# A change to a kernel

A Trainium2 kernel in Tile for eight cores. Each change is traced through the code before it is run; then its result is given, and at the end why.

## The inputs

From the reference program:

~~~python
kernel_name = 'mk_sandwich_d1_jaxref_r8_28b76e'
_drawn_inputs = setup_float32
def setup_float32(seed: int=0):
    np.random.seed(seed)
    _w = jnp.asarray
    def _L0_attn_setup():
        import jax, jax.numpy as jnp
        import numpy as np
        N_HEAD = 32
        ROPE_BASE = 10000.0
        def _rope_cos_sin(T, n_elem, dtype):
            theta = 1.0 / ROPE_BASE ** (jnp.arange(0, n_elem, 2, dtype=dtype) / n_elem)
            seq_idx = jnp.arange(T, dtype=dtype)
            idx_theta = jnp.outer(seq_idx, theta)
            idx_theta2 = jnp.concatenate([idx_theta, idx_theta], axis=-1)
            return (jnp.cos(idx_theta2), jnp.sin(idx_theta2))
        def _apply_rope(x, cos, sin):
            d2 = x.shape[-1] // 2
            rot = jnp.concatenate([-x[..., d2:], x[..., :d2]], axis=-1)
            return x * cos + rot * sin
        key = jax.random.key(0)
        k1, k2, k3, k4 = jax.random.split(key, 4)
        B, T, C = (1, 256, 512)
        s_in = 1.0 / np.sqrt(C)
        return {'x': jax.random.normal(k1, (B, T, C), jnp.float32), 'w_attn': jax.random.normal(k2, (3 * C, C), jnp.float32) * s_in, 'w_proj': jax.random.normal(k3, (C, C), jnp.float32) * s_in, 'adapter_wte': jax.random.normal(k4, (10, C), jnp.float32), 'gating': jnp.ones((1,), jnp.float32)}
    _L0_attn_in = _L0_attn_setup()
    def _L0_ffn_setup():
        import jax, jax.numpy as jnp
        import numpy as np
        D = 512
        F = 1376
        B, S = (4, 256)
        key = jax.random.key(0)
        k_x, k_g, k_u, k_d = jax.random.split(key, 4)
        scale = 0.02
        return {'x': jax.random.normal(k_x, (B, S, D), dtype=jnp.float32), 'W_gate': jax.random.normal(k_g, (F, D), dtype=jnp.float32) * scale, 'W_up': jax.random.normal(k_u, (F, D), dtype=jnp.float32) * scale, 'W_down': jax.random.normal(k_d, (D, F), dtype=jnp.float32) * scale}
    _L0_ffn_in = _L0_ffn_setup()
    _d = {'L0_attn_x': _L0_attn_in['x'], 'L0_attn_w_attn': _L0_attn_in['w_attn'], 'L0_attn_w_proj': _L0_attn_in['w_proj'], 'L0_attn_adapter_wte': _L0_attn_in['adapter_wte'], 'L0_attn_gating': _L0_attn_in['gating'], 'L0_ffn_W_gate': _L0_ffn_in['W_gate'], 'L0_ffn_W_up': _L0_ffn_in['W_up'], 'L0_ffn_W_down': _L0_ffn_in['W_down']}
    _x0 = _d['L0_attn_x']
    _d['L0_attn_x'] = jax.random.normal(jax.random.fold_in(jax.random.key(0), 1), (2, 1024, 512), dtype=_x0.dtype)
    del _x0
    return _d
def setup_float32(seed=0):
    import zlib
    import numpy as np
    out = dict(_drawn_inputs(seed))
    spreads = {}
    factors = {}
    for name, (base, spread) in spreads.items():
        noise = np.random.default_rng([zlib.crc32(name.encode()), seed]).standard_normal(out[name].shape)
        drawn = base * np.exp(spread * noise) if base else spread * noise
        out[name] = jnp.asarray(drawn.astype(out[name].dtype))
    for name, factor in factors.items():
        out[name] = (out[name] * factor).astype(out[name].dtype)
    return out
def setup_inputs():
    return {k: jnp.asarray(v).astype(jnp.bfloat16) for k, v in setup_float32(0).items()}
~~~

## The kernel

This version passes the check below.

~~~python
from contextlib import ExitStack
import numpy as np
import ml_dtypes
import concourse.bass as bass
from concourse import mybir
BF = mybir.dt.bfloat16
F32 = mybir.dt.float32
ACTF = mybir.ActivationFunctionType
ALU = mybir.AluOpType
AX = mybir.AxisListType
T = 1024
C = 512
HD = 16
NH = 8
AT = 10
FH = 688
EXCH = [(0, 512), (512, 512)]
GQ = 256
def input_shard_spec():
    return {
        "L0_attn_w_proj": (("core_a", "core_b", "hbm"), None),
        "L0_ffn_W_gate": ("core_a", ("core_b", "hbm")),
        "L0_ffn_W_up": ("core_a", ("core_b", "hbm")),
        "L0_ffn_W_down": (("core_a", "core_b", "hbm"), None),
    }
def _constants():
    bf = ml_dtypes.bfloat16
    theta = 1.0 / 10000.0 ** (np.arange(0, HD, 2, dtype=np.float32) / HD)
    ang = np.outer(np.arange(T, dtype=np.float32), theta)
    ang = np.concatenate([ang, ang], axis=1).T
    cos = np.tile(np.cos(ang), (NH, 1)).astype(bf)
    sin = np.tile(np.sin(ang), (NH, 1)).astype(bf)
    rot = np.zeros((128, 128), np.float32)
    for h in range(NH):
        for d in range(8):
            rot[h * HD + d + 8, h * HD + d] = -1.0
            rot[h * HD + d, h * HD + d + 8] = 1.0
    p = np.arange(128)
    pos = p // HD
    head = 4 * (pos // 2 % 2) + 2 * (pos // 4) + pos % 2
    small = np.zeros((128, 32), np.float32)
    for m in range(4):
        small[:, 24 + m] = pos % 4 == m
    for h in range(NH):
        small[:, 8 + h] = head == h
        small[:80, 16 + h] = p[:80] // AT == h
    small[:, 2] = 1e-5
    small[:, 3] = -0.5
    sq = np.concatenate([np.eye(128), rot], axis=1).astype(bf)
    return np.concatenate([cos, sin], axis=1), sq, small
def kernel(tc, ins, outs):
    nc = tc.nc
    pid = nc.partition_id()
    batch = pid // 4
    hg = pid % 4
    trig_np, sq_np, small_np = _constants()
    trig_d = nc.inline_tensor(trig_np, name="trig")
    sq_d = nc.inline_tensor(sq_np, name="sqc")
    small_d = nc.inline_tensor(small_np, name="smallc")
    x = ins["L0_attn_x"]
    w_attn = ins["L0_attn_w_attn"]
    w_proj = ins["L0_attn_w_proj"]
    wte = ins["L0_attn_adapter_wte"]
    gating = ins["L0_attn_gating"]
    Wg = ins["L0_ffn_W_gate"]
    Wu = ins["L0_ffn_W_up"]
    Wd = ins["L0_ffn_W_down"]
    out = outs[0]
    groups = [list(range(8))]
    V, G, A, PE = nc.vector, nc.gpsimd, nc.scalar, nc.tensor
    ET = mybir.EngineType
    st = ExitStack()
    with st:
        cst = st.enter_context(tc.sbuf_pool(name="cst", bufs=1))
        wk = st.enter_context(tc.sbuf_pool(name="wk", bufs=2))
        pS = st.enter_context(tc.psum_pool(name="pS", bufs=2))
        pY = st.enter_context(tc.psum_pool(name="pY", bufs=1))
        pM = st.enter_context(tc.psum_pool(name="pM", bufs=3))
        st.enter_context(tc.manual_schedule(engines={ET.PE, ET.Activation, ET.DVE, ET.SP, ET.Pool}))
        def ctile(shape, dt, name):
            return cst.tile(shape, dt, name=name)
        xres = [ctile([128, C], BF, f"xres{e}") for e in range(2)]
        def load_x(e, eng):
            eng.dma_start(out=xres[e][:], in_=x[:, bass.ds(pid * 64 + 512 * e, 64), :])
        def load_w(i, eng):
            rows = w_attn[bass.ds(hg * 128 + i * C, 128), :]
            eng.dma_start(out=wat[:, i, :], in_=rows)
        sq = ctile([128, 256], BF, "sq")
        small = ctile([128, 32], F32, "small")
        wat = ctile([128, 3, C], BF, "wat")
        trig = ctile([128, 2, T], BF, "trig")
        trig_src = trig_d[:, :].rearrange("p (a t) -> p a t", a=2)
        wte8 = ctile([80, C], BF, "wte8")
        gt = ctile([80, 1], BF, "gt")
        wpn = ctile([64, C], BF, "wpn")
        wdn = ctile([64, 2 * FH], BF, "wdn")
        wdl = ctile([64, 96], BF, "wdl")
        wgu = ctile([128, 2, 6, 128], BF, "wgu")
        load_x(0, nc.sync)
        nc.scalar.dma_start(out=sq[:], in_=sq_d[:, :])
        load_w(0, nc.scalar)
        load_x(1, nc.sync)
        load_w(1, nc.scalar)
        load_w(2, nc.sync)
        nc.gpsimd.dma_start(out=small[:], in_=small_d[:, :])
        nc.scalar.dma_start(out=trig[:, :, 0:512], in_=trig_src[:, :, 0:512])
        nc.sync.dma_start(out=wpn[:], in_=w_proj[:, :])
        nc.sync.dma_start(out=wdn[:], in_=Wd[:, :])
        nc.sync.dma_start(out=wdl[:].rearrange("p (a f) -> p a f", a=2),
                          in_=Wd[:, :].rearrange("p (a f) -> p a f", a=2)[:, :, 640:688])
        for i, w in enumerate((Wg, Wu)):
            nc.sync.dma_start(out=wgu[:, i, 0:5, :], in_=w[0:640, :].rearrange("(t p) c -> p t c", p=128))
            nc.sync.dma_start(out=wgu[0:48, i, 5, :], in_=w[640:688, :])
        nc.sync.dma_start(out=trig[:, :, 512:T], in_=trig_src[:, :, 512:T])
        nc.gpsimd.dma_start(out=wte8[:], in_=wte[None, :, :].broadcast_to([NH, AT, C]))
        nc.gpsimd.dma_start(out=gt[:], in_=gating[None, :].broadcast_to([80, 1]))
        xTr = [ctile([128, 8, 4, 64], BF, f"xTr{e}") for e in range(2)]
        wpdall = ctile([128, 8, 15, 64], BF, "wpdall")
        wgall = ctile([128, 8, 2, FH], BF, "wgall")
        rcs = [ctile([128, 8, nq // 8], BF, f"rc{e}") for e, (q0, nq) in enumerate(EXCH)]
        oalls = [[ctile([128, 8, C], BF, "oall0")], [ctile([128, 8, 256], BF, f"oall1{k}") for k in range(2)]]
        shared = [t[:] for t in xTr + [wpdall, wgall] + rcs + oalls[0] + oalls[1]]
        cx = st.enter_context(tc.collective(replica_groups=groups, shared_outs=shared, sems=len(shared)))
        sems = dict(zip([ap.tensor.name for ap in shared], cx.sems))
        incs = {}
        def send(dst, dst_ap, src, **pattern):
            k = dst[:].tensor.name
            incs[k] = cx.remote_dma_broadcast_einops(dst_ap, src, remote_sem=sems[k], **pattern)
        def arrive(dst):
            k = dst[:].tensor.name
            cx.wait_inc(sems[k], incs[k], acquire=[dst[:]])
        A2A = dict(rearrange="R p (S t) -> S p R t")
        AG = dict(repeat="R p f -> S p R f")
        ident = sq[:, 0:128]
        rotT = sq[:, 128:256]
        mhalf = small[:, 3:4]
        wm = ctile([128, 256], BF, "wm")
        V.memset(wm[:], 0.0)
        avb = ctile([80, NH, HD + 1], BF, "avb")
        G.memset(avb[:], 0.0)
        zero = wm[:, 0:128]
        va = ctile([128, 8, NH, 32], BF, "va")
        G.memset(va[:], 1.0)
        wpd = ctile([128, 15, 64], BF, "wpd")
        V.memset(wpd[96:128, 14, :], 0.0)
        junk = ctile([128, 8], BF, "junk")
        A.activation(junk[:], wm[:, 0:8], ACTF.Exp)
        ps = pM.tile([128, 256], F32, name="ps_warm", tag="m")
        for i in range(20):
            PE.matmul(ps[:], wm[:, 0:128], wm[:], start=True, stop=True)
        ycur = {0: pY.tile([128, 2, 256], F32, name="y")}
        started = set()
        def warm(k):
            if ycur:
                ((g, y),) = ycur.items()
            else:
                g, y = None, pY.tile([128, 2, 256], F32, name="y")
            for i in range(k):
                PE.matmul(y[:, 0, :], zero, wm[:], start=g not in started, stop=True, skip_group_check=True)
        def rstd_of(rs, var, n, p=128):
            V.tensor_scalar(rs, var, 1e-5, None, ALU.add)
            G.tensor_tensor(rs, rs, mhalf[0:p, :].broadcast_to([p, n]), ALU.pow)
        waT = ctile([128, 3, 4, 128], BF, "waT")
        def attn_weight(i):
            ps = pM.tile([128, 4, 128], BF, name="ps_wa", tag="m")
            for cc in range(4):
                o = ps[:, cc, :]
                if i < 2:
                    o = o.rearrange("p (r h e) -> p h r e", r=2, h=2)
                PE.transpose(o, wat[:, i, cc * 128:(cc + 1) * 128], ident)
            A.copy(waT[:, i, :, :], ps[:])
        xTs = [ctile([128, 2, 4, 4, 64], BF, f"xTs{e}") for e in range(2)]
        qk = ctile([128, 2, T], BF, "qk")
        kT = ctile([128, 4, T], BF, "kT")
        def stat_rows(src, n):
            s6 = wk.tile([128, 6], F32, name="s6", bufs=4)
            mv = wk.tile([128, 2], F32, name="mvt", bufs=4)
            rs = wk.tile([128, 1], F32, name="rst", bufs=4)
            V.bn_stats(s6[0:n, :], src)
            V.bn_aggr(mv[0:n, :], s6[0:n, :])
            rstd_of(rs[0:n, :], mv[0:n, 1:2], 1, n)
            return mv, rs
        def tokens(e, mv, rs):
            xn = wk.tile([128, C], BF, name="xn")
            V.tensor_scalar(xn[:], xres[e][:], mv[:, 0:1], rs[:], ALU.subtract, ALU.mult)
            for b in range(2):
                ps = pM.tile([128, 4, 64], BF, name="ps_xt", tag="m")
                for cc in range(4):
                    PE.transpose(ps[:, cc, :], xn[64 * b:64 * b + 64, cc * 128:(cc + 1) * 128],
                                 ident[64 * b:64 * b + 64, 64 * b:64 * b + 64])
                (A.copy if b else V.tensor_copy)(
                    xTs[e][:, b, :, :, :], ps[:, None, :, :].broadcast_to([128, 4, 4, 64]))
            send(xTr[e], xTr[e][:].rearrange("p r a t -> p r (a t)"), xTs[e][:].rearrange("p b s a t -> p (b s a t)"),
                 **A2A)
        def quarter(qt, act=False):
            copy = A.copy if act else V.tensor_copy
            xr, r0 = xTr[qt // 2], 4 * (qt % 2)
            sl = slice(qt * 256, qt * 256 + 256)
            ps = pM.tile([128, 2, 256], F32, name="ps_qk", tag="m")
            for i in range(2):
                for cc in range(4):
                    PE.matmul(ps[:, i, :], waT[:, i, cc, :], xr[:, r0:r0 + 4, cc, :], start=cc == 0, stop=cc == 3)
                if i == 0 and not act:
                    yield
            yield
            raw = wk.tile([128, 2, 256], BF, name="raw")
            copy(raw[:], ps[:])
            t1 = wk.tile([128, 2, 256], BF, name="t1")
            t2 = wk.tile([128, 2, 256], BF, name="t2")
            V.tensor_tensor(t1[:], raw[:], trig[:, 0:1, sl].broadcast_to([128, 2, 256]), ALU.mult)
            yield
            ps = pM.tile([128, 2, 256], F32, name="ps_rot", tag="m")
            PE.matmul(ps[:].rearrange("p i t -> p (i t)"), rotT, raw[:].rearrange("p i t -> p (i t)"), start=True,
                      stop=True)
            yield
            V.tensor_tensor(t2[:], ps[:], trig[:, 1:2, sl].broadcast_to([128, 2, 256]), ALU.mult)
            V.tensor_tensor(qk[:, :, sl], t1[:], t2[:], ALU.add)
            for m in range(4):
                V.tensor_scalar(kT[:, m, sl], qk[:, 1, sl], small[:, 24 + m:25 + m], None, ALU.mult)
            yield
            ps = pM.tile([128, 2, NH, HD], F32, name="ps_v", tag="m")
            for t in range(2):
                for cc in range(4):
                    for b in range(2):
                        PE.matmul(ps[64 * b:64 * b + 64, t, :, :], xr[:, r0 + 2 * t + b, cc, :], waT[:, 2, cc, :],
                                  start=cc == 0, stop=cc == 3)
            yield
            copy(va[:, qt * 2:qt * 2 + 2, :, 0:HD], ps[:])
            yield
        akb = ctile([128, NH, AT], BF, "akb")
        def adapter():
            wteT = ctile([128, 4, 80], BF, "wteT")
            ps = pM.tile([128, 4, 80], BF, name="ps_wte", tag="m")
            for cc in range(4):
                PE.transpose(ps[:, cc, :], wte8[:, cc * 128:(cc + 1) * 128], ident[0:80, 0:80])
            A.copy(wteT[:], ps[:])
            yield
            hmg = ctile([80, NH], F32, "hmg")
            V.tensor_scalar(hmg[:], small[0:80, 16:24], gt[:], None, ALU.mult)
            V.tensor_copy(avb[:, :, HD], small[0:80, 16:24])
            ps = pM.tile([128, 512], F32, name="ps_ak", tag="m")
            for cc in range(4):
                PE.matmul(ps[:, 0:AT], waT[:, 1, cc, :], wteT[:, cc, 0:AT], start=cc == 0, stop=cc == 3)
            V.tensor_tensor(akb[:], ps[:, None, 0:AT].broadcast_to([128, NH, AT]),
                            small[:, 8:16].unsqueeze(2).broadcast_to([128, NH, AT]), ALU.mult)
            ps = pM.tile([128, 512], F32, name="ps_av", tag="m")
            for cc in range(4):
                PE.matmul(ps[0:80, 0:128], wteT[:, cc, :], waT[:, 2, cc, :], start=cc == 0, stop=cc == 3)
            V.tensor_tensor(avb[:, :, 0:HD], ps[0:80, 0:128].rearrange("p (h d) -> p h d", h=NH),
                            hmg[:].unsqueeze(2).broadcast_to([80, NH, HD]), ALU.mult)
            yield
        wgT = ctile([128, 2, FH], BF, "wgT")
        wgl = ctile([128, 4, 2, 2, 48], BF, "wgl")
        def chunk_in(c):
            if c < 10:
                f0 = (c // 5) * FH + (c % 5) * 128
                return wdn[:, f0:f0 + 128]
            return wdl[:]
        def wpd_part():
            ps = pM.tile([128, 16, 64], BF, name="ps_wpd", tag="m")
            for cc in range(4):
                PE.transpose(ps[:, cc, :], wpn[:, cc * 128:(cc + 1) * 128], ident[0:64, 0:64])
            for c in range(11):
                np_ = 128 if c < 10 else 96
                PE.transpose(ps[0:np_, 4 + c, :], chunk_in(c), ident[0:64, 0:64])
            V.tensor_copy(wpd[:, 0:14, :], ps[:, 0:14, :])
            V.tensor_copy(wpd[0:96, 14, :], ps[0:96, 14, :])
            send(wpdall, wpdall[:].rearrange("p r a b -> p r (a b)"), wpd[:].rearrange("p a b -> p (a b)"), **AG)
        def wgu_part():
            for i in range(2):
                ps = pM.tile([128, FH], BF, name="ps_wg", tag="m")
                for c in range(6):
                    k = 128 if c < 5 else 48
                    PE.transpose(ps[:, c * 128:c * 128 + k], wgu[0:k, i, c, :], ident[0:k, 0:k])
                yield
                V.tensor_copy(wgT[:, i, :], ps[:])
            send(wgall, wgall[:].rearrange("p r a b -> p r (a b)"), wgT[:].rearrange("p a b -> p (a b)"), **AG)
            yield
        def ffn_arrive():
            arrive(wpdall)
            arrive(wgall)
            G.tensor_copy(wgl[:].rearrange("p g u b f -> p (g u) b f"),
                          wgall[:, :, :, 640:688].rearrange("p (b g) u f -> p (g u) b f", b=2))
        yTs = [ctile([128, nq], BF, f"yT{e}") for e, (q0, nq) in enumerate(EXCH)]
        def width(g, j):
            return GQ if j <= 2 * g else 128
        def scores(g, j, hf):
            n = width(g, j)
            qs = g * GQ + GQ - n
            s = pS.tile([128, 2, 2, 256], F32, name="s")
            for eo in range(2):
                for r in range(2):
                    rr = 64 * r
                    PE.matmul(s[:, r, eo, 0:n], kT[rr:rr + 64, 2 * hf + eo, j * 128:(j + 1) * 128],
                              qk[rr:rr + 64, 0, qs:qs + n], start=eo == 0, stop=True, skip_group_check=True)
            return s
        def expo(g, j, hf, s):
            n = width(g, j)
            pt = wk.tile([128, 4, 256], BF, name="pt", bufs=6)
            A.activation(pt[:, :, 0:n], s[:, :, :, 0:n].rearrange("p a b n -> p (a b) n"), ACTF.Exp, scale=0.25)
            if j >= 2 * g:
                d = pt[:, :, 0:128]
                G.affine_select(d, d, pattern=[[0, 4], [1, 128]], compare_op=ALU.is_ge, fill=0.0, base=0,
                                channel_multiplier=-1)
            return pt
        def adapter_part(g):
            sa = pM.tile([128, 512], F32, name="sa", tag="m")
            PE.matmul(sa[0:80, 0:GQ], akb[:], qk[:, 0, g * GQ:g * GQ + GQ], start=True, stop=True)
            pa = wk.tile([80, GQ], BF, name="pa")
            A.activation(pa[:], sa[0:80, 0:GQ], ACTF.Exp, scale=float(1.0 / np.sqrt(C)))
            yield
            ya = pM.tile([128, 2, NH, HD + 1], F32, name="ya", tag="m")
            for u in range(2):
                PE.matmul(ya[:, u, :, :].rearrange("p h d -> p (h d)"), pa[:, u * 128:u * 128 + 128],
                          avb[:].rearrange("p h d -> p (h d)"), start=u == 0, stop=True, skip_group_check=True)
            yield
            rda = wk.tile([128, 2, NH], F32, name="rda")
            V.reciprocal(rda[:], ya[:, :, :, HD])
            V.tensor_tensor(yad[g][:].rearrange("p u h d -> p (u h) d"),
                            ya[:, :, :, 0:HD].rearrange("p u h d -> p (u h) d"),
                            rda[:].rearrange("p u h -> p (u h)").unsqueeze(2).broadcast_to([128, 2 * NH, HD]),
                            ALU.mult)
            yield
        def av(g, j, hf, pt):
            n = width(g, j)
            if g not in ycur:
                ycur[g] = pY.tile([128, 2, GQ], F32, name="y")
            y = ycur[g]
            started.add(g)
            for r in range(4):
                PE.matmul(y[32 * r:32 * r + 32, hf, GQ - n:GQ], va[:, j, 4 * hf + r, :], pt[:, r, 0:n],
                          start=j == 0 and hf == 0, stop=True, skip_group_check=True)
        yraw, yad = {}, {}
        def finish_y(g):
            q0 = g * GQ
            if g < 3:
                yield 1
            raw = yraw.pop(g)
            yp = pM.tile([128, 2, NH, 32], BF, name="yp", tag="m")
            for u in range(2):
                for hf in range(2):
                    PE.transpose(yp[:, u, 4 * hf:4 * hf + 4, :].rearrange("p r d -> p (r d)"),
                                 raw[:, hf, u * 128:u * 128 + 128], ident)
            rd = wk.tile([128, 2, NH], F32, name="rd")
            yy = wk.tile([128, 2, NH, HD], BF, name="yy")
            V.reciprocal(rd[:], yp[:, :, :, HD])
            V.tensor_tensor(yy[:].rearrange("p u h d -> p (u h) d"),
                            yp[:, :, :, 0:HD].rearrange("p u h d -> p (u h) d"),
                            rd[:].rearrange("p u h -> p (u h)").unsqueeze(2).broadcast_to([128, 2 * NH, HD]),
                            ALU.mult)
            V.tensor_tensor(yy[:], yy[:], yad.pop(g)[:], ALU.add)
            if g == 3:
                warm(10)
            yield 1
            ps = pM.tile([128, 2, 128], BF, name="ps_yt", tag="m")
            for u in range(2):
                PE.transpose(ps[:, u, :], yy[:, u, :, :].rearrange("p h d -> p (h d)"), ident)
            for e, (e0, nq) in enumerate(EXCH):
                if e0 <= q0 < e0 + nq:
                    V.tensor_copy(yTs[e][:, q0 - e0:q0 - e0 + GQ], ps[:].rearrange("p u n -> p (u n)"))
                    if q0 + GQ == e0 + nq:
                        send(rcs[e], rcs[e][:], yTs[e][:], **A2A)
                        if g == 3:
                            warm(8)
                        tails.append(layer_tail(e))
            yield
        prog = {}
        def layer_tail(e):
            q0, nq = EXCH[e]
            t = nq // 8
            n = 2 * t
            fin = e == 1
            if not fin:
                yield 2
                ffn_arrive()
            arrive(rcs[e])
            rc = rcs[e]
            ps = pM.tile([128, 512], F32, name="ps_pr", tag="m")
            for cc in range(4):
                for b in range(2):
                    PE.matmul(ps[b * t:(b + 1) * t, :], rc[:, 4 * b + cc, :], wpdall[:, :, cc, :],
                              start=cc == 0, stop=cc == 3)
            mv, rs = stat_rows(ps[0:n, :], n)
            yield 1
            x1 = wk.tile([128, C], F32, name="x1")
            V.scalar_tensor_tensor(x1[:], ps[:], rs[:], xres[e][:], ALU.mult, ALU.add)
            shift = wk.tile([128, 1], F32, name="shift")
            V.tensor_tensor(shift[:], mv[:, 0:1], rs[:], ALU.mult)
            mv, rs = stat_rows(x1[0:n, :], n)
            yield 1
            if fin:
                warm(20)
            x1s = wk.tile([128, C], F32, name="x1s")
            G.tensor_tensor(x1s[:], x1[:], shift[:].broadcast_to([128, C]), ALU.subtract)
            xm = wk.tile([128, C], BF, name="xm")
            V.tensor_scalar(xm[0:n, :], x1[0:n, :], mv[0:n, 0:1], rs[0:n, :], ALU.subtract, ALU.mult)
            yield 1
            if not fin:
                yield 1
            ps = pM.tile([128, 4, 128], BF, name="ps_xt2", tag="m")
            for cc in range(4):
                PE.transpose(ps[:, cc, 0:n], xm[0:n, cc * 128:(cc + 1) * 128], ident[0:n, 0:n])
            x2T = wk.tile([128, 4, 128], BF, name="x2T")
            V.tensor_copy(x2T[:, :, 0:n], ps[:, :, 0:n])
            if fin:
                warm(5)
            yield 1
            hT = wk.tile([128, 11, 128], BF, name="hT")
            def gate_up(c0, ps, gus=(0, 1)):
                ncn = min(2, 11 - c0)
                np_ = 128 if c0 < 10 else 96
                for gu in gus:
                    for ci in range(ncn):
                        c = c0 + ci
                        for cc in range(4):
                            if c < 10:
                                f0 = (c % 5) * 128
                                lhs = wgall[:, cc + 4 * (c // 5), gu, f0:f0 + 128]
                            else:
                                lhs = wgl[:, cc, gu, :, :].rearrange("p b f -> p (b f)")
                            PE.matmul(ps[0:np_, gu, ci, 0:n], lhs, x2T[:, cc, 0:n], start=cc == 0, stop=cc == 3)
            def silu(c0, ps):
                ncn = min(2, 11 - c0)
                np_ = 128 if c0 < 10 else 96
                sg = wk.tile([128, 2, 128], F32, name="sg")
                A.activation(sg[0:np_, 0:ncn, 0:n], ps[0:np_, 0, 0:ncn, 0:n], ACTF.Silu)
                V.tensor_tensor(hT[0:np_, c0:c0 + ncn, 0:n], sg[0:np_, 0:ncn, 0:n], ps[0:np_, 1, 0:ncn, 0:n], ALU.mult)
            def silu_act(c0, ps):
                ncn = min(2, 11 - c0)
                np_ = 128 if c0 < 10 else 96
                th = wk.tile([128, 2, 128], BF, name="th")
                A.activation(th[0:np_, 0:ncn, 0:n], ps[0:np_, 0, 0:ncn, 0:n], ACTF.Tanh, scale=0.5)
                return th
            def silu_dve(c0, ps, th):
                ncn = min(2, 11 - c0)
                np_ = 128 if c0 < 10 else 96
                sg = wk.tile([128, 2, 128], F32, name="sg")
                V.scalar_tensor_tensor(sg[0:np_, 0:ncn, 0:n], th[0:np_, 0:ncn, 0:n], 1.0, ps[0:np_, 0, 0:ncn, 0:n],
                                       ALU.add, ALU.mult)
                V.scalar_tensor_tensor(hT[0:np_, c0:c0 + ncn, 0:n], sg[0:np_, 0:ncn, 0:n], 0.5,
                                       ps[0:np_, 1, 0:ncn, 0:n], ALU.mult, ALU.mult)
            def down(c0, ps):
                for c in range(c0, min(11, c0 + 2)):
                    np_ = 128 if c < 10 else 96
                    PE.matmul(ps[0:n, :], hT[0:np_, c, 0:n], wpdall[0:np_, :, 4 + c, :], start=c == 0, stop=c == 10)
            def gu_tile():
                return pM.tile([128, 2, 2, 128], F32, name="ps_gu", tag="m")
            if fin:
                pd = pY.tile([128, 512], F32, name="y")
                for c0 in range(0, 14, 2):
                    if c0 < 11:
                        pg = gu_tile()
                        gate_up(c0, pg)
                        silu(c0, pg)
                    if c0 >= 4:
                        down(c0 - 4, pd)
                    yield
                down(10, pd)
                ps = pd
            else:
                old = None
                for c0 in range(0, 11, 2):
                    pg = gu_tile()
                    gate_up(c0, pg, (0,))
                    if old:
                        silu_dve(*old)
                    yield
                    gate_up(c0, pg, (1,))
                    old = (c0, pg, silu_act(c0, pg))
                    yield
                silu_dve(*old)
                yield
                ps = pM.tile([128, 512], F32, name="ps_dn", tag="m")
                for c0 in range(0, 11, 2):
                    down(c0, ps)
                    prog[e] = "down" if c0 < 10 else "done"
                    yield
            mv, rs = stat_rows(ps[0:n, :], n)
            yield
            fn = wk.tile([128, C], F32, name="fn")
            ot = ctile([n, C], BF, f"ot{e}")
            cuts = [(0, 256), (256, 512)] if fin else [(0, 512)]
            for k, (c0, c1) in enumerate(cuts):
                V.tensor_scalar(fn[:, c0:c1], ps[:, c0:c1], mv[:, 0:1], rs[:], ALU.subtract, ALU.mult)
                V.tensor_tensor(ot[:, c0:c1], fn[:, c0:c1], x1s[:, c0:c1], ALU.add)
                send(oalls[e][k], oalls[e][k][:], ot[:, c0:c1], **AG)
            yield 3
            for k, (c0, c1) in enumerate(cuts):
                arrive(oalls[e][k])
                for b in range(2):
                    nc.sync.dma_start(out=out[b, q0:q0 + nq, c0:c1].rearrange("(s i) c -> i s c", s=8),
                                      in_=oalls[e][k][b * t:(b + 1) * t, :, :])
            yield
        mv0, rs0 = stat_rows(xres[0][:], 128)
        attn_weight(0)
        mv1, rs1 = stat_rows(xres[1][:], 128)
        warm(6)
        tokens(0, mv0, rs0)
        attn_weight(1)
        warm(4)
        tokens(1, mv1, rs1)
        attn_weight(2)
        wpd_part()
        ada = adapter()
        next(ada)
        warm(4)
        arrive(xTr[0])
        qa, qb = quarter(0, True), quarter(1, True)
        for q in (qa, qb, qa, qa, qa, qb, qb, qa):
            next(q)
        chunks = [(g, j, hf) for g in range(4) for j in range(2 * g + 2) for hf in range(2)]
        first = {g: chunks.index((g, 0, 0)) for g in range(4)}
        last = {g: max(i for i, c in enumerate(chunks) if c[0] == g) for g in range(4)}
        ready = {0, 1}
        def rest():
            arrive(xTr[1])
            yield from wgu_part()
            for qt in range(2, 4):
                yield from quarter(qt)
                ready.add(qt)
        adq, fins, tails, base = [], [], [], [rest()]
        now = [0]
        held = {}
        def step(q):
            while q:
                if held.get(id(q[0]), 0) > now[0]:
                    return False
                try:
                    held[id(q[0])] = now[0] + (next(q[0]) or 0)
                    return True
                except StopIteration:
                    held.pop(id(q.pop(0)), None)
            return False
        def begin(g):
            yraw[g] = wk.tile([128, 2, GQ], BF, name="yraw")
            yad[g] = wk.tile([128, 2, NH, HD], BF, name="yad")
            adq.append(adapter_part(g))
        def ahead(i):
            if i >= len(chunks):
                return
            g = chunks[i][0]
            if i == first[g] and g:
                while g not in ready:
                    step(base)
                begin(g)
            ss[i] = scores(*chunks[i])
        def late(k):
            if k < 0:
                return
            g, j, hf = chunks[k]
            av(g, j, hf, pts.pop(k))
            if k == last[g]:
                V.tensor_copy(yraw[g][:], ycur.pop(g)[:])
                fins.append(finish_y(g))
        def first_tasks():
            next(ada)
            begin(0)
            yield
            next(qa)
            next(qb)
            next(qb)
            yield
            next(qb)
            yield
        ss, pts = {}, {}
        base.insert(0, first_tasks())
        ahead(0)
        pts[0] = expo(*chunks[0], ss.pop(0))
        for i in range(0, len(chunks) + 2, 2):
            ahead(i + 1)
            for k in (i, i + 1):
                if k and k < len(chunks):
                    pts[k] = expo(*chunks[k], ss.pop(k))
            late(i - 2)
            late(i - 1)
            if i == 0:
                step(base)
            step(adq)
            done = step(fins)
            done = step(tails) or step(base) or done
            done = step(base) or step(tails) or done
            if ycur and (i < 8 or not done):
                warm(5 if i == 0 else 3 if i < 8 else 1)
            ahead(i + 2)
            now[0] += 1
        def drain(q, k=99):
            while k and step(q):
                now[0] += 4
                k -= 1
        now[0] += 4
        drain(fins)
        last_tail = [tails.pop()]
        while prog.get(0) is None:
            drain(tails, 1)
        drain(last_tail, 1)
        while prog[0] != "done":
            drain(tails, 1)
        drain(last_tail, 1)
        drain(tails, 1)
        drain(last_tail, 2)
        drain(tails, 1)
        drain(last_tail, 3)
        while tails or last_tail:
            drain(tails, 1)
            drain(last_tail, 1)
~~~

## The check

Each version is built for the chip and then run in the instruction-level simulator with its race detector on. The run must end, and the outputs must be finite and agree with the reference within bounds. A version can fail by a data race, a semaphore race, a deadlock, NaN or inf, wrong values, a read of memory that it has not written, or a refusal by the build. The simulator fills memory that was never written with NaN and refuses most reads of bytes that still belong to an earlier tile. Tile gives a tile its slot at its first write; tiles of one tag take their slots in the order in which the code first writes them, while other ready work may be reordered; a deadlock over slots is found when the kernel is built.

## Change 1, to the kernel above

~~~diff
--- before.py
+++ after.py
@@ -16,6 +16,7 @@
 FH = 688
 EXCH = [(0, 512), (512, 512)]
 GQ = 256
+SAFE = 300.0
 def input_shard_spec():
     return {
         "L0_attn_w_proj": (("core_a", "core_b", "hbm"), None),
@@ -171,6 +172,7 @@
             A.copy(waT[:, i, :, :], ps[:])
         xTs = [ctile([128, 2, 4, 4, 64], BF, f"xTs{e}") for e in range(2)]
         qk = ctile([128, 2, T], BF, "qk")
+        mqk = ctile([128, 2, 5], F32, "mqk")
         kT = ctile([128, 4, T], BF, "kT")
         def stat_rows(src, n):
             s6 = wk.tile([128, 6], F32, name="s6", bufs=4)
@@ -217,6 +219,7 @@
             V.tensor_tensor(qk[:, :, sl], t1[:], t2[:], ALU.add)
             for m in range(4):
                 V.tensor_scalar(kT[:, m, sl], qk[:, 1, sl], small[:, 24 + m:25 + m], None, ALU.mult)
+            V.tensor_reduce(mqk[:, :, qt + 1], qk[:, :, sl], AX.X, ALU.max, apply_absolute_value=True)
             yield
             ps = pM.tile([128, 2, NH, HD], F32, name="ps_v", tag="m")
             for t in range(2):
@@ -243,6 +246,8 @@
                 PE.matmul(ps[:, 0:AT], waT[:, 1, cc, :], wteT[:, cc, 0:AT], start=cc == 0, stop=cc == 3)
             V.tensor_tensor(akb[:], ps[:, None, 0:AT].broadcast_to([128, NH, AT]),
                             small[:, 8:16].unsqueeze(2).broadcast_to([128, NH, AT]), ALU.mult)
+            V.tensor_reduce(mqk[:, 1, 0:1], ps[:, 0:AT], AX.X, ALU.max, apply_absolute_value=True)
+            G.tensor_scalar(mqk[:, 1, 0:1], mqk[:, 1, 0:1], float(4.0 / np.sqrt(C)), None, ALU.mult)
             ps = pM.tile([128, 512], F32, name="ps_av", tag="m")
             for cc in range(4):
                 PE.matmul(ps[0:80, 0:128], wteT[:, cc, :], waT[:, 2, cc, :], start=cc == 0, stop=cc == 3)
@@ -331,6 +336,81 @@
                 PE.matmul(y[32 * r:32 * r + 32, hf, GQ - n:GQ], va[:, j, 4 * hf + r, :], pt[:, r, 0:n],
                           start=j == 0 and hf == 0, stop=True, skip_group_check=True)
         yraw, yad = {}, {}
+        safe = {}
+        def guard(e):
+            b2 = wk.tile([128, 3], F32, name="b2")
+            V.tensor_reduce(b2[:, 0:1], mqk[:, 0, 2 * e + 1:2 * e + 3], AX.X, ALU.max)
+            V.tensor_reduce(b2[:, 1:2], mqk[:, 1, 0:2 * e + 3], AX.X, ALU.max)
+            V.tensor_scalar(b2[:, 2:3], b2[:, 0:1], b2[:, 1:2], 1e30, ALU.mult, ALU.min)
+            yield
+            ps = pM.tile([128, 512], F32, name="ps_gd", tag="m")
+            PE.matmul(ps[0:1, 0:NH], b2[:, 2:3], small[:, 8:16], start=True, stop=True)
+            yield
+            top = wk.tile([1, 1], F32, name="top")
+            ok = ctile([1, 1], mybir.dt.int32, f"ok{e}")
+            V.tensor_reduce(top[:], ps[0:1, 0:NH], AX.X, ALU.max)
+            V.tensor_scalar(ok[:], top[:], SAFE, None, ALU.is_le)
+            yield
+            safe[e] = nc.values_load(ok[:], engines=[ET.PE, ET.Activation, ET.DVE, ET.Pool], min_val=0, max_val=1)
+            yield
+        def exact(e):
+            for u in range(EXCH[e][1] // 128):
+                qt = EXCH[e][0] // 128 + u
+                q = slice(qt * 128, qt * 128 + 128)
+                K = qt * 128 + 128
+                yo = pY.tile([128, NH, 32], F32, name="yo", tag="y")
+                for h in range(NH):
+                    r, m = h // 2 % 2, 2 * (h // 4) + h % 2
+                    rows = slice(64 * r, 64 * r + 64)
+                    sp = pS.tile([128, T], F32, name="s")
+                    sx = wk.tile([128, T], F32, name="sx")
+                    for k0 in range(0, K, 512):
+                        k1 = min(K, k0 + 512)
+                        PE.matmul(sp[:, k0:k1], qk[rows, 0, q], kT[rows, m, k0:k1], start=True, stop=True)
+                    V.tensor_copy(sx[:, 0:K], sp[:, 0:K])
+                    d = sx[:, K - 128:K]
+                    G.affine_select(d, d, pattern=[[-1, 128]], compare_op=ALU.is_ge, fill=-3e38, base=0,
+                                    channel_multiplier=1)
+                    mx = wk.tile([128, 1], F32, name="mx")
+                    V.tensor_reduce(mx[:], sx[:, 0:K], AX.X, ALU.max)
+                    V.tensor_scalar(mx[:], mx[:], -0.25, None, ALU.mult)
+                    px = wk.tile([128, T], BF, name="px")
+                    A.activation(px[:, 0:K], sx[:, 0:K], ACTF.Exp, bias=mx[:], scale=0.25)
+                    pp = pM.tile([128, 8, 128], BF, name="pp", tag="m")
+                    for j in range(qt + 1):
+                        PE.transpose(pp[:, j, :], px[:, j * 128:j * 128 + 128], ident)
+                    pt = wk.tile([128, 8, 128], BF, name="ptx")
+                    V.tensor_copy(pt[:, 0:qt + 1, :], pp[:, 0:qt + 1, :])
+                    for j in range(qt + 1):
+                        PE.matmul(yo[:, h, :], pt[:, j, :], va[:, j, h, :], start=j == 0, stop=j == qt)
+                rx = wk.tile([128, NH], F32, name="rx")
+                yx = wk.tile([128, NH, HD], F32, name="yx")
+                V.reciprocal(rx[:], yo[:, :, HD])
+                V.tensor_tensor(yx[:], yo[:, :, 0:HD], rx[:].unsqueeze(2).broadcast_to([128, NH, HD]), ALU.mult)
+                sa = pM.tile([128, NH, AT], F32, name="sax", tag="m")
+                PE.matmul(sa[:].rearrange("p h a -> p (h a)"), qk[:, 0, q], akb[:].rearrange("p h a -> p (h a)"),
+                          start=True, stop=True)
+                ma = wk.tile([128, NH], F32, name="ma")
+                V.tensor_reduce(ma[:], sa[:], AX.X, ALU.max)
+                da = wk.tile([128, NH, AT], F32, name="da")
+                V.tensor_tensor(da[:], sa[:], ma[:].unsqueeze(2).broadcast_to([128, NH, AT]), ALU.subtract)
+                pa = wk.tile([128, NH * AT], BF, name="pax")
+                A.activation(pa[:], da[:].rearrange("p h a -> p (h a)"), ACTF.Exp, scale=float(1.0 / np.sqrt(C)))
+                pq = pM.tile([128, 128], BF, name="pq", tag="m")
+                PE.transpose(pq[0:80, :], pa[:], ident)
+                pat = wk.tile([80, 128], BF, name="pat")
+                V.tensor_copy(pat[:], pq[0:80, :])
+                ya = pM.tile([128, NH, HD + 1], F32, name="yax", tag="m")
+                PE.matmul(ya[:].rearrange("p h d -> p (h d)"), pat[:], avb[:].rearrange("p h d -> p (h d)"),
+                          start=True, stop=True)
+                V.reciprocal(rx[:], ya[:, :, HD])
+                za = wk.tile([128, NH, HD], F32, name="za")
+                V.tensor_tensor(za[:], ya[:, :, 0:HD], rx[:].unsqueeze(2).broadcast_to([128, NH, HD]), ALU.mult)
+                yb = wk.tile([128, NH, HD], BF, name="yb")
+                V.tensor_tensor(yb[:], yx[:], za[:], ALU.add)
+                pz = pM.tile([128, 128], BF, name="pz", tag="m")
+                PE.transpose(pz[:], yb[:].rearrange("p h d -> p (h d)"), ident)
+                V.tensor_copy(yTs[e][:, u * 128:u * 128 + 128], pz[:])
         def finish_y(g):
             q0 = g * GQ
             if g < 3:
@@ -359,6 +439,8 @@
                 if e0 <= q0 < e0 + nq:
                     V.tensor_copy(yTs[e][:, q0 - e0:q0 - e0 + GQ], ps[:].rearrange("p u n -> p (u n)"))
                     if q0 + GQ == e0 + nq:
+                        with tc.If(safe[e] < 1):
+                            exact(e)
                         send(rcs[e], rcs[e][:], yTs[e][:], **A2A)
                         if g == 3:
                             warm(8)
@@ -518,6 +600,7 @@
             for qt in range(2, 4):
                 yield from quarter(qt)
                 ready.add(qt)
+            yield from guard(1)
         adq, fins, tails, base = [], [], [], [rest()]
         now = [0]
         held = {}
@@ -564,6 +647,7 @@
             yield
         ss, pts = {}, {}
         base.insert(0, first_tasks())
+        fins.append(guard(0))
         ahead(0)
         pts[0] = expo(*chunks[0], ss.pop(0))
         for i in range(0, len(chunks) + 2, 2):
~~~

### Trace

1. The diff, hunk by hunk.
- `SAFE = 300.0` is a constant.
- `mqk` [128, 2, 5] F32 is a new one-slot tile.
- `quarter` writes `mqk[:, :, qt + 1]` on the Vector engine.
- `adapter` writes `mqk[:, 1, 0:1]` from PSUM, then scales it on GpSimd.
- `guard(e)` reads `mqk`, uses one `pM` tile (tag m) and loads `ok{e}` into registers as `safe[e]`.
- `exact(e)` uses `pY` (tag y), `pS` (name s), `pM` (tag m) and many `wk` names, and rewrites `yTs[e]`.
- `finish_y` gains `with tc.If(safe[e] < 1): exact(e)` before the send.
- `rest` ends with `guard(1)`, and `fins` starts with `guard(0)`.

2. PSUM sizes. `pS` has two 4 KiB slots (4 banks), `pM` has three of 2 KiB (3 banks), and `pY` has one (1 bank): 8 in all, the whole of PSUM. `sp` [128, 1024] F32 is 4 KiB and fits the s slot, with its matmuls cut at 512 columns, one bank each. `yo` [128, 8, 32] F32 is 1 KiB with tag y. `pp` [128, 8, 128] BF is 2 KiB. The tiles named "y" and `yo` with `tag="y"` share the single bank of `pY`. Space closes.

3. Operands of the new instructions. The reductions run on the Vector engine along the free axis. The GpSimd scaling touches `mqk` in SBUF, and `affine_select` touches `sx`, which was copied out of PSUM first, so GpSimd never meets PSUM. The guard's matmul has two F32 operands, `b2[:, 2:3]` and `small[:, 8:16]`. `qk[rows, 0, q]` and `kT[rows, m, ...]` start on the same partitions, 0 or 64. Nothing illegal appears. SBUF growth is roughly 20 KiB per partition, mostly `sx`, `px` and `ptx`, against a total well below the limit.

4. Who writes `mqk` before `guard(0)` reads it? The setup loop is `for q in (qa, qb, qa, qa, qa, qb, qb, qa)`. With `act=True` a quarter yields after the qk matmuls, after `t1`, after the rotation, and then after the `kT` block that now holds the reduce. `qa` gets five steps, so column 1 is written. `qb` gets three, stopping after the rotation, so column 2 is not written. It is written at `qb`'s fourth step, in the second segment of `first_tasks`.

5. Loop trip i = 0, `now[0]` = 0. `if i == 0: step(base)` runs the first segment of `first_tasks`: `next(ada)` (column 0 of row 1) and `begin(0)`. Then comes `step(adq)`, then `done = step(fins)`. The head of `fins` is `guard(0)`, with no hold, so its first segment issues: `V.tensor_reduce(b2[:, 0:1], mqk[:, 0, 2 * e + 1:2 * e + 3], ...)`, columns 1 and 2. Only afterwards does `step(tails) or step(base)` issue the second segment with `next(qb)`. Both instructions are on the Vector queue, in this order under `manual_schedule`. Column 2 of `mqk`, in rows 0 and 1, is therefore read before any write. This is a real fault, met when the simulator runs.

6. Is `safe[0]` set before the `If`? `guard(0)` has four yielding segments, at i = 0, 2, 4, 6, so the Python name exists by i = 6. `guard(1)` follows quarter 3 in `base`; with up to two base steps per trip during g = 3 it can finish before `finish_y(3)` is drained. No missing key arises.

7. When is `exact(0)` traced? Chunks: g=0 holds 0–3, g=1 holds 4–11, g=2 holds 12–23, g=3 holds 24–39. `finish_y(0)` waits behind `guard(0)` and starts at i = 8 (now 4). Its segments fall at i = 8, 10 and 12. `finish_y(1)`, appended at i = 12 by `late(11)`, starts at i = 14 (now 7) and yields 1. The `yp` segment falls at i = 16 (now 8). The third segment, holding `tc.If(safe[0] < 1)` and `exact(0)`, falls at i = 18 (now 9).

8. What holds the y slot at i = 18? `late(11)` popped `ycur[1]` into `yraw` at i = 12. At i = 14 `late(12)` calls `av(2, 0, 0, ...)`, which does `ycur[g] = pY.tile(...)` and writes it, taking the only slot. By i = 18 `late(16)` and `late(17)` have been issued. Chunks 18 to 23 still have `av` matmuls into the same tile, and its evacuation `V.tensor_copy(yraw[g][:], ycur.pop(g)[:])` comes with `late(23)` at i = 24.

9. Can `yo` get a slot? The first write of `yo` is the matmul `PE.matmul(yo[:, h, :], pt[:, j, :], va[:, j, h, :], ...)` inside the `If` at i = 18. It must wait for the release of g = 2's `y`, which depends on all that tile's accessors. The remaining accessors are TensorE matmuls and a Vector copy issued after the `If`. PE and DVE are in the fixed engine list, and the block is a discrete unit, so the later `av` calls cannot be moved ahead of it. `yo` waits for `y`, and `y`'s end waits for the block containing `yo`: a cycle. The branch being untaken at run time does not matter, since slots are assigned at build.

10. Does the same happen at e = 1? After the loop `ycur[3]` has been popped. `finish_y(3)` calls `warm(10)`, whose empty-`ycur` branch makes a fresh y that ends with its matmuls, so `yo` can follow. That instance closes. In `pS`, at i = 18 both pending score tiles have already been consumed by `expo`, so `sp` has its slots.

11. Ranking. Two faults are certain: the y-slot cycle of steps 8 and 9, and the unwritten `mqk` column of step 5. The slot cycle is met when the kernel is built; the read is met only in simulation. The forecast is a deadlock over the `pY` slot, with the uninitialised read as runner-up.

Verdict before the run: it deadlocks (chance of passing: 3 in 100).

### Result

The version deadlocked.

~~~text
concourse.bass_interp.DeadlockException: Deadlock detected!
Tile yo_828 (needed by I-827, BassTileConditionalBlock from kernel.py::442) is waiting for a slot of tag 'y' of pool 'pY' (bufs=1); all of that tag's slots are held by y_727.
If the tiles on a line above must be live at the same time, raise bufs= for their tag or give some of them another tag.
Core 0, ins I-1576, InstRemoteDMABroadcastHostgenTriggerAnt from kernel.py::129 deadlocked waiting for instruction I-1575, InstTensorCopy from kernel.py::413 to complete in instruction I-1576
Core 0, ins I-1576, InstRemoteDMABroadcastHostgenTriggerAnt from kernel.py::129 deadlocked waiting for instruction I-990, InstTensorCopy from kernel.py::413 to complete in instruction I-1576
Core 0, ins I-1576, InstRemoteDMABroadcastHostgenTriggerAnt from kernel.py::129 deadlocked waiting for instruction I-827, BassTileConditionalBlock from kernel.py::442 to start in instruction I-1576
Core 0, ins I-1578, InstTensorReduce from kernel.py::342 deadlocked waiting for instruction I-827, BassTileConditionalBlock from kernel.py::442 to start in instruction I-1578
Core 0, ins I-1579, InstTensorReduce from kernel.py::343 deadlocked waiting for instruction I-1578, InstTensorReduce from kernel.py::342 to start in instruction I-1579
Core 0, ins I-1580, InstTensorScalarPtr from kernel.py::344 deadlocked waiting for instruction I-1578, InstTensorReduce from kernel.py::342 to complete in instruction I-1580
Core 0, ins I-1580, InstTensorScalarPtr from kernel.py::344 deadlocked waiting for instruction I-1579, InstTensorReduce from kernels/tile_own
~~~

## Trying a fix

Steps 8 and 9 found it: `yo_828`, needed by block I-827, waits for tag 'y' (bufs=1), held by `y_727`. The repair needs accumulator space free at both blocks; `pS` has it, while `pM` is crowded. Step 5's early read of `mqk` is mended as well.

~~~diff
--- before.py
+++ after.py
@@ -359,5 +359,5 @@
                 q = slice(qt * 128, qt * 128 + 128)
                 K = qt * 128 + 128
-                yo = pY.tile([128, NH, 32], F32, name="yo", tag="y")
+                yo = pS.tile([128, NH, 32], F32, name="yo", tag="s")
                 for h in range(NH):
                     r, m = h // 2 % 2, 2 * (h // 4) + h % 2
@@ -643,4 +643,5 @@
             next(qb)
             next(qb)
+            fins.append(guard(0))
             yield
             next(qb)
@@ -648,5 +649,4 @@
         ss, pts = {}, {}
         base.insert(0, first_tasks())
-        fins.append(guard(0))
         ahead(0)
         pts[0] = expo(*chunks[0], ss.pop(0))
~~~

At either block every score tile has been consumed, so `yo` takes one s slot and `sp` rotates through the other; PSUM stays at 8 banks. `guard(0)` now runs at i = 2 to 8, after column 2 is written, and `exact(0)` moves to i = 20, where only `ps_gd` stays open in `pM`. `guard(1)` ends at i = 22. The remaining risk is a hidden fault in the register load or the conditional block, which no run has reached. Chance of passing: 77 in 100.

The patched version deadlocked.

~~~text
concourse.bass_interp.DeadlockException: Deadlock detected!
Tile pp_871 (needed by I-857, BassTileConditionalBlock from kernel.py::442) is waiting for a slot of tag 'm' of pool 'pM' (bufs=3); only 1 of that tag's slots is held (by ps_gd_827), but this control-flow block can't start until as many are free as its body uses.
If the tiles on a line above must be live at the same time, raise bufs= for their tag or give some of them another tag.
Core 0, ins I-1606, InstRemoteDMABroadcastHostgenTriggerAnt from kernel.py::129 deadlocked waiting for instruction I-1199, InstTensorCopy from kernel.py::413 to complete in instruction I-1606
Core 0, ins I-1606, InstRemoteDMABroadcastHostgenTriggerAnt from kernel.py::129 deadlocked waiting for instruction I-1605, InstTensorCopy from kernel.py::413 to complete in instruction I-1606
[cut]
~~~

### A second try, on top of the first

The wait on tag 'y' is gone: the first cause was right, but the patch fell short, because a control-flow block claims its slots together. `pp_871`, needed by block I-857, has 1 of 3 m slots held by `ps_gd_827`; the body's m tiles `pp`, `sax`, `pq`, `yax` and `pz` make it ask for all 3. At i = 18 `guard(1)` writes `ps_gd`; at i = 20 `step(fins)` traces the block before `step(base)` reads that tile, so its release comes behind the block. Change 1's `tag="m"` lines in `exact` set this off. The repair must free both blocks from open m tiles: `exact(1)` would likewise meet a `ps_gu` left open by `layer_tail(0)`. Moving `guard(1)` cures one block only; moving the five tiles to `pS` cures both. The message is cut.

~~~diff
--- before.py
+++ after.py
@@ -377,5 +377,5 @@
                     px = wk.tile([128, T], BF, name="px")
                     A.activation(px[:, 0:K], sx[:, 0:K], ACTF.Exp, bias=mx[:], scale=0.25)
-                    pp = pM.tile([128, 8, 128], BF, name="pp", tag="m")
+                    pp = pS.tile([128, 8, 128], BF, name="pp", tag="s")
                     for j in range(qt + 1):
                         PE.transpose(pp[:, j, :], px[:, j * 128:j * 128 + 128], ident)
@@ -388,5 +388,5 @@
                 V.reciprocal(rx[:], yo[:, :, HD])
                 V.tensor_tensor(yx[:], yo[:, :, 0:HD], rx[:].unsqueeze(2).broadcast_to([128, NH, HD]), ALU.mult)
-                sa = pM.tile([128, NH, AT], F32, name="sax", tag="m")
+                sa = pS.tile([128, NH, AT], F32, name="sax", tag="s")
                 PE.matmul(sa[:].rearrange("p h a -> p (h a)"), qk[:, 0, q], akb[:].rearrange("p h a -> p (h a)"),
                           start=True, stop=True)
@@ -397,9 +397,9 @@
                 pa = wk.tile([128, NH * AT], BF, name="pax")
                 A.activation(pa[:], da[:].rearrange("p h a -> p (h a)"), ACTF.Exp, scale=float(1.0 / np.sqrt(C)))
-                pq = pM.tile([128, 128], BF, name="pq", tag="m")
+                pq = pS.tile([128, 128], BF, name="pq", tag="s")
                 PE.transpose(pq[0:80, :], pa[:], ident)
                 pat = wk.tile([80, 128], BF, name="pat")
                 V.tensor_copy(pat[:], pq[0:80, :])
-                ya = pM.tile([128, NH, HD + 1], F32, name="yax", tag="m")
+                ya = pS.tile([128, NH, HD + 1], F32, name="yax", tag="s")
                 PE.matmul(ya[:].rearrange("p h d -> p (h d)"), pat[:], avb[:].rearrange("p h d -> p (h d)"),
                           start=True, stop=True)
@@ -409,5 +409,5 @@
                 yb = wk.tile([128, NH, HD], BF, name="yb")
                 V.tensor_tensor(yb[:], yx[:], za[:], ALU.add)
-                pz = pM.tile([128, 128], BF, name="pz", tag="m")
+                pz = pS.tile([128, 128], BF, name="pz", tag="s")
                 PE.transpose(pz[:], yb[:].rearrange("p h d -> p (h d)"), ident)
                 V.tensor_copy(yTs[e][:, u * 128:u * 128 + 128], pz[:])
~~~

The block now asks only for the two s slots, and both are free at i = 20 and after the loop, since `expo` has read every score tile. Inside, `yo` holds one slot while `sp` and `pp` take turns in the other, each copied out before the next; `sax`, `pq`, `yax` and `pz` follow after `yo` is read. Each fits 4 KiB. What remains is a fault in the register load or the branch itself. Chance of passing: 80 in 100.

The patched version passed the check.

The run confirms that both blocks now get their slots; the patched version was not run on a chip. The output does not show whether any core took the arm, so the values that `exact` computes may be untested. The patch cures the fault. It gives up overlap inside `exact`, where `sp` and `pp` alternate in one slot. "asks only for the two s slots" holds for PSUM alone: the body takes `wk` slots too. "set this off" leaves out the first patch, whose shift from i = 18 to 20 met `ps_gd`. No run tested the `guard(0)` move alone.

## Why change 1 failed

A conditional block is placed as one unit. A slot that its body needs must be released by instructions that do not come behind the block. This rule comes from Tile's slot handling and the messages, and an untaken arm does not loosen it.

Before the change no block stood among the `av` calls, and each group's `y` tile was copied out before the next `y` was written, so one slot was enough.

The second message adds that the block cannot start until as many slots of a tag are free as its body uses. One free slot to rotate through is therefore not enough when the body takes all of them. A single tile left open across a `yield`, with its reader behind the block, then stops it.

On a chip. The build stops while the instructions are being ordered, so no program exists and nothing reaches a chip.

The trace in hindsight. Steps 7 to 9 decided it: they name the tag, the block and the holder's remaining accessors.

Step 6 is false in its timing: "two base steps per trip during g = 3". By recount, `guard(1)` starts at i = 18, just after the block, and `safe[1]` is set at i = 22, while `late` is still on g = 2. Its conclusion that the name exists in time holds.

The second fault, step 5's unwritten column 2 of `mqk`, holds in the code but was not shown by a run, since the build stopped first. The patched version lacks it, because `fins.append(guard(0))` follows the `next(qb)` that writes the column. That move alone would not cure the deadlock: at i = 20 the `y` tile of g = 2 still holds the slot.

Step 10's closing of e = 1 covers tag y. The trace did not count the m slots at either block. In the failing version none was held at i = 18, but after the loop `layer_tail(0)` holds a `ps_gu` open when `exact(1)` is traced. By the rule of the second message, that block would likely have stopped the build even with `yo` moved. The patched version takes no m slot in either block.

To carry over. When a conditional block is inserted into a hand-ordered loop, count for every tag that its body allocates from how many slots the body uses, find which tiles of that tag are live at the trip where the block is issued, and check whether any of their remaining accessors come after the block.
